# Reordering of the next chunk's z, bc and r jobs over the sixteen state steps, with the shared PSUM bank table, in a hand-synchronised Mamba and FP4 feed-forward pipeline

A Trainium2 kernel in raw Bass, reviewed for correctness before it was run.

## The reference

~~~python
import numpy as np
import jax
import jax.numpy as jnp
def _softmax(x, axis=-1):
    return jax.nn.softmax(x, axis=axis)
def _gelu(x):
    return jax.nn.gelu(x, approximate=True)
def _silu(x):
    return jax.nn.silu(x)
def _sigmoid(x):
    return jax.nn.sigmoid(x)
def _layernorm(x, axis=-1, eps=1e-05):
    m = jnp.mean(x, axis=axis, keepdims=True)
    v = jnp.var(x, axis=axis, keepdims=True)
    return (x - m) / jnp.sqrt(v + eps)
def _scatter_add(tgt, idx, src, axis=0):
    return tgt.at[idx].add(src)
def _segment_sum(src, seg, n):
    return jax.ops.segment_sum(src, seg, n)
kernel_name = 'mk_seq_postln_d1_jaxref_r8_e93d8a'
def setup_inputs(seed: int=0):
    np.random.seed(seed)
    _w = jnp.asarray
    def _L0_attn_setup():
        import jax, jax.numpy as jnp
        import numpy as np
        from jax import lax
        D_MODEL, D_STATE, D_CONV, EXPAND = (128, 16, 4, 2)
        D_INNER = D_MODEL * EXPAND
        B, L = (2, 256)
        def _silu(v):
            return v * jax.nn.sigmoid(v)
        def _forward(x, W_in, conv_w, conv_b, W_x, A_log, D_param, dt_bias, W_out):
            Bb, Ll, _ = x.shape
            xz = x @ W_in
            x_branch, z = jnp.split(xz, 2, axis=-1)
            xc = lax.conv_general_dilated(x_branch.transpose(0, 2, 1), conv_w, window_strides=(1,), padding=[(D_CONV - 1, 0)], dimension_numbers=('NCH', 'OIH', 'NCH'), feature_group_count=D_INNER)
            xc = _silu(xc + conv_b[None, :, None]).transpose(0, 2, 1)
            ssm = xc @ W_x
            B_par = ssm[..., :D_STATE]
            C_par = ssm[..., D_STATE:2 * D_STATE]
            dt = jax.nn.softplus(ssm[..., -1:] + dt_bias[None, None, :])
            A = -jnp.exp(A_log)
            def step(h, inp):
                xt, dtt, Bt, Ct = inp
                dA = jnp.exp(dtt[:, :, None] * A[None])
                h = h * dA + (dtt * xt)[:, :, None] * Bt[:, None, :]
                y = jnp.einsum('bds,bs->bd', h, Ct)
                return (h, y)
            h0 = jnp.zeros((Bb, D_INNER, D_STATE), dtype=x.dtype)
            xs = (xc.transpose(1, 0, 2), dt.transpose(1, 0, 2), B_par.transpose(1, 0, 2), C_par.transpose(1, 0, 2))
            _, ys = lax.scan(step, h0, xs)
            y = ys.transpose(1, 0, 2)
            y = y + xc * D_param[None, None, :]
            y = y * _silu(z)
            return y @ W_out
        key = jax.random.key(seed)
        ks = jax.random.split(key, 8)
        x = jax.random.normal(ks[0], (B, L, D_MODEL), dtype=jnp.float32)
        W_in = jax.random.normal(ks[1], (D_MODEL, 2 * D_INNER), dtype=jnp.float32) / np.sqrt(D_MODEL)
        conv_w = jax.random.normal(ks[2], (D_INNER, 1, D_CONV), dtype=jnp.float32) / np.sqrt(D_CONV)
        conv_b = jax.random.normal(ks[3], (D_INNER,), dtype=jnp.float32) * 0.01
        W_x = jax.random.normal(ks[4], (D_INNER, 2 * D_STATE + 1), dtype=jnp.float32) / np.sqrt(D_INNER)
        A_log = jnp.log(jnp.broadcast_to(jnp.arange(1, D_STATE + 1, dtype=jnp.float32)[None, :], (D_INNER, D_STATE)))
        D_param = jnp.ones((D_INNER,), dtype=jnp.float32)
        dt_bias = jax.random.normal(ks[5], (D_INNER,), dtype=jnp.float32) * 0.1
        W_out = jax.random.normal(ks[6], (D_INNER, D_MODEL), dtype=jnp.float32) / np.sqrt(D_INNER)
        return {'x': x, 'W_in': W_in, 'conv_w': conv_w, 'conv_b': conv_b, 'W_x': W_x, 'A_log': A_log, 'D_param': D_param, 'dt_bias': dt_bias, 'W_out': W_out}
    _L0_attn_in = _L0_attn_setup()
    def _L0_ffn_setup():
        import jax, jax.numpy as jnp
        import numpy as np
        BLOCK = 16
        _GRID = jnp.array([0.0, 0.5, 1.0, 1.5, 2.0, 3.0, 4.0, 6.0], dtype=jnp.float32)
        _MID = jnp.array([0.25, 0.75, 1.25, 1.75, 2.5, 3.5, 5.0], dtype=jnp.float32)
        def fp4_quant_dequant(x):
            shape = x.shape
            xb = x.reshape(shape[:-1] + (shape[-1] // BLOCK, BLOCK))
            scale = jnp.max(jnp.abs(xb), axis=-1, keepdims=True) / 6.0
            scale = jnp.maximum(scale, jnp.float32(1e-12))
            xn = xb / scale
            idx = jnp.searchsorted(_MID, jnp.abs(xn))
            q = _GRID[idx] * jnp.sign(xn) * scale
            return q.reshape(shape)
        def fp4_linear(x, w):
            xq = fp4_quant_dequant(x)
            wq = fp4_quant_dequant(w)
            return jnp.einsum('bsk,nk->bsn', xq, wq)
        key = jax.random.key(seed)
        k1, k2, k3, k4 = jax.random.split(key, 4)
        H, I = (128, 352)
        x = jax.random.normal(k1, (4, 512, H), dtype=jnp.float32)
        w_gate = jax.random.normal(k2, (I, H), dtype=jnp.float32) * 0.02
        w_up = jax.random.normal(k3, (I, H), dtype=jnp.float32) * 0.02
        w_down = jax.random.normal(k4, (H, I), dtype=jnp.float32) * 0.02
        return {'x': x, 'w_gate': w_gate, 'w_up': w_up, 'w_down': w_down}
    _L0_ffn_in = _L0_ffn_setup()
    _d = {'L0_attn_x': _L0_attn_in['x'], 'L0_attn_W_in': _L0_attn_in['W_in'], 'L0_attn_conv_w': _L0_attn_in['conv_w'], 'L0_attn_conv_b': _L0_attn_in['conv_b'], 'L0_attn_W_x': _L0_attn_in['W_x'], 'L0_attn_A_log': _L0_attn_in['A_log'], 'L0_attn_D_param': _L0_attn_in['D_param'], 'L0_attn_dt_bias': _L0_attn_in['dt_bias'], 'L0_attn_W_out': _L0_attn_in['W_out'], 'L0_ffn_w_gate': _L0_ffn_in['w_gate'], 'L0_ffn_w_up': _L0_ffn_in['w_up'], 'L0_ffn_w_down': _L0_ffn_in['w_down']}
    _x0 = _d['L0_attn_x']
    _d['L0_attn_x'] = jax.random.normal(jax.random.fold_in(jax.random.key(seed), 1), (2, 2048, 128), dtype=_x0.dtype)
    del _x0
    return _d
def reference(L0_attn_x, L0_attn_W_in, L0_attn_conv_w, L0_attn_conv_b, L0_attn_W_x, L0_attn_A_log, L0_attn_D_param, L0_attn_dt_bias, L0_attn_W_out, L0_ffn_w_gate, L0_ffn_w_up, L0_ffn_w_down):
    def _L0_attn_ref(x, W_in, conv_w, conv_b, W_x, A_log, D_param, dt_bias, W_out):
        import jax, jax.numpy as jnp
        import numpy as np
        from jax import lax
        D_MODEL, D_STATE, D_CONV, EXPAND = (128, 16, 4, 2)
        D_INNER = D_MODEL * EXPAND
        B, L = (2, 256)
        def _silu(v):
            return v * jax.nn.sigmoid(v)
        def _forward(x, W_in, conv_w, conv_b, W_x, A_log, D_param, dt_bias, W_out):
            Bb, Ll, _ = x.shape
            xz = x @ W_in
            x_branch, z = jnp.split(xz, 2, axis=-1)
            xc = lax.conv_general_dilated(x_branch.transpose(0, 2, 1), conv_w, window_strides=(1,), padding=[(D_CONV - 1, 0)], dimension_numbers=('NCH', 'OIH', 'NCH'), feature_group_count=D_INNER)
            xc = _silu(xc + conv_b[None, :, None]).transpose(0, 2, 1)
            ssm = xc @ W_x
            B_par = ssm[..., :D_STATE]
            C_par = ssm[..., D_STATE:2 * D_STATE]
            dt = jax.nn.softplus(ssm[..., -1:] + dt_bias[None, None, :])
            A = -jnp.exp(A_log)
            def step(h, inp):
                xt, dtt, Bt, Ct = inp
                dA = jnp.exp(dtt[:, :, None] * A[None])
                h = h * dA + (dtt * xt)[:, :, None] * Bt[:, None, :]
                y = jnp.einsum('bds,bs->bd', h, Ct)
                return (h, y)
            h0 = jnp.zeros((Bb, D_INNER, D_STATE), dtype=x.dtype)
            xs = (xc.transpose(1, 0, 2), dt.transpose(1, 0, 2), B_par.transpose(1, 0, 2), C_par.transpose(1, 0, 2))
            _, ys = lax.scan(step, h0, xs)
            y = ys.transpose(1, 0, 2)
            y = y + xc * D_param[None, None, :]
            y = y * _silu(z)
            return y @ W_out
        return _forward(x, W_in, conv_w, conv_b, W_x, A_log, D_param, dt_bias, W_out)
    def _L0_ffn_ref(x, w_gate, w_up, w_down):
        import jax, jax.numpy as jnp
        import numpy as np
        BLOCK = 16
        _GRID = jnp.array([0.0, 0.5, 1.0, 1.5, 2.0, 3.0, 4.0, 6.0], dtype=jnp.float32)
        _MID = jnp.array([0.25, 0.75, 1.25, 1.75, 2.5, 3.5, 5.0], dtype=jnp.float32)
        def fp4_quant_dequant(x):
            shape = x.shape
            xb = x.reshape(shape[:-1] + (shape[-1] // BLOCK, BLOCK))
            scale = jnp.max(jnp.abs(xb), axis=-1, keepdims=True) / 6.0
            scale = jnp.maximum(scale, jnp.float32(1e-12))
            xn = xb / scale
            idx = jnp.searchsorted(_MID, jnp.abs(xn))
            q = _GRID[idx] * jnp.sign(xn) * scale
            return q.reshape(shape)
        def fp4_linear(x, w):
            xq = fp4_quant_dequant(x)
            wq = fp4_quant_dequant(w)
            return jnp.einsum('bsk,nk->bsn', xq, wq)
        gate = fp4_linear(x, w_gate)
        y = fp4_linear(x, w_up)
        h = jax.nn.silu(gate) * y
        return fp4_linear(h, w_down)
    x = L0_attn_x
    x = _layernorm(x + _L0_attn_ref(x, L0_attn_W_in, L0_attn_conv_w, L0_attn_conv_b, L0_attn_W_x, L0_attn_A_log, L0_attn_D_param, L0_attn_dt_bias, L0_attn_W_out), axis=-1)
    x = _layernorm(x + _L0_ffn_ref(x, L0_ffn_w_gate, L0_ffn_w_up, L0_ffn_w_down), axis=-1)
    return x
_drawn_inputs = setup_inputs
def setup_inputs(seed=0):
    import zlib
    import numpy as np
    out = dict(_drawn_inputs(seed))
    spreads = {'L0_attn_D_param': (1.0, 0.2)}
    factors = {'L0_attn_conv_b': 8.0,
     'L0_attn_dt_bias': 2.754,
     'L0_ffn_w_gate': 5.719,
     'L0_ffn_w_up': 5.584,
     'L0_ffn_w_down': 5.606}
    for name, (base, spread) in spreads.items():
        noise = np.random.default_rng([zlib.crc32(name.encode()), seed]).standard_normal(out[name].shape)
        drawn = base * np.exp(spread * noise) if base else spread * noise
        out[name] = jnp.asarray(drawn.astype(out[name].dtype))
    for name, factor in factors.items():
        out[name] = (out[name] * factor).astype(out[name].dtype)
    return out
~~~

## The kernel before

This version deadlocked:

~~~text
DeadlockException: Deadlock detected!
simulate(): machine quiescent with 27 timeline(s) still parked — deadlock:
  core 0 I-1850: parked on SemWait { wait: SyncWait { sync_type: semaphore, id: 106, ant_name: Some("x_turned"), wait_mode: sem_ge_imm, wait_value: Some(2), wait_reg: None }, receive_overhead_ns: 8 }
  core 0 I-1851: parked on DeviceAcquire { device: Engine { engine: Activation, component: WAIT_STAGE }, role: OTHER, parts: DeviceParts { mask: 65535, mode: 0 } }
  core 0 I-1852: parked on DeviceAcquire { device: Engine { engine: Activation, component: WAIT_STAGE }, role: OTHER, parts: DeviceParts { mask: 65535, mode: 0 } }
  core 0 I-1854: parked on DeviceAcquire { device: Engine { engine: Activation, component: WAIT_STAGE }, role: OTHER, parts: DeviceParts { mask: 65535, mode: 0 } }
  core 0 I-1856: parked on DeviceAcquire { device: Engine { engine: Activation, component: WAIT_STAGE }, role: OTHER, parts: DeviceParts { mask: 65535, mode: 0 } }
  core 0 I-1857: parked on DeviceAcquire { device: Engine { engine: Activation, component: WAIT_STAGE }, role: OTHER, parts: DeviceParts { mask: 65535, mode: 0 } }
  core 0 I-1858: parked on DeviceAcquire { device: Engine { engine: Activation, component: WAIT_STAGE }, role: OTHER, parts: DeviceParts { mask: 65535, mode: 0 } }
  core 0 I-1860: parked on DeviceAcquire { device: Engine { engine: Activation, component: WAIT_STAGE }, role: OTHER, parts: DeviceParts { mask: 65535, mode: 0 } }
[cut]
~~~

~~~python
from contextlib import ExitStack
import concourse.bass as bass
from concourse import mybir
F32 = mybir.dt.float32
BF16 = mybir.dt.bfloat16
I32 = mybir.dt.int32
ALU = mybir.AluOpType
ACT = mybir.ActivationFunctionType
AX_X = mybir.AxisListType.X
P = 128
T = 512
TT = T // P
DM = 128
NH = 2
DI = NH * P
NS = 16
NTAP = 4
HALO = NTAP - 1
FI = 352
FJ = -(-FI // P)
FP = FJ * P
QB = 16
XBLK = TT * DM // QB
HBLK = TT * FI // QB
WCOLS = 2 * FP + FI
EPS = 1e-5
SOFTPLUS_CUT = 30.0
EXPONENT = 0x7F800000
HALF_BIT = 0x00400000
MAGIC = float(2 ** 22)
SHRINK = 1.0 + 2.0 ** -22
N_DECAY, N_DRIVE, N_H, N_CROW, N_PROD = 4, 2, 4, 4, 4
VEC_STATES = (3, 7, 11)
POOL_STATES = tuple(s for s in range(NS) if s not in VEC_STATES)
LOOK = 2
class Chunk:
    def __init__(self, block, side):
        self.block, self.side = block, side
        self.i = block * 2 + side
    def next(self):
        return Chunk(self.block, 1) if self.side == 0 else Chunk(self.block + 1, 0)
    def prev(self):
        return Chunk(self.block - 1, 1) if self.side == 0 else Chunk(self.block, 0)
def first_chunk(c):
    return isinstance(c.i, int) and c.i == 0
def at_least(eng, sem, value):
    if isinstance(value, int) and value <= 0:
        return
    eng.wait_ge(sem, value)
def mamba_ffn_program(nc, x, W_in, conv_w, conv_b, W_x, A_log, D_param, dt_bias, W_out,
                      w_gate, w_up, w_down, eye, selector, out):
    n_seq, seq_len, _ = x.shape
    n_chunks = n_seq * seq_len // T
    assert n_seq == 2 and seq_len % T == 0 and n_chunks % 2 == 0
    ctx = ExitStack()
    with ctx:
        def sb(name, shape, dt=F32):
            return ctx.enter_context(nc.sbuf_tensor(name, shape, dt))
        def bank(name):
            return ctx.enter_context(nc.psum_tensor(name, [P, T], F32))
        def sem(name):
            return ctx.enter_context(nc.semaphore(name))
        ident = sb("ident", [P, P])
        sel = sb("sel", [3 * 2 * NS, 2 * NS, P], BF16)
        w_in = sb("w_in", [P, 2 * DI])
        taps_bc = sb("taps_bc", [P, DI, NTAP])
        w_conv = sb("w_conv", [P, NTAP, DI])
        conv_bias = sb("conv_bias", [P, NH])
        w_x = sb("w_x", [P, NH, 2 * NS + 1])
        w_dt = sb("w_dt", [P, NH, P])
        a_neg = sb("a_neg", [P, NH, NS])
        d_skip = sb("d_skip", [P, NH])
        dt_b = sb("dt_b", [P, NH])
        w_out = sb("w_out", [P, NH, DM])
        w_raw = sb("w_raw", [P, WCOLS])
        w_quant = sb("w_quant", [P, 3 * FP])
        gate_t = sb("gate_t", [P, FP])
        up_t = sb("up_t", [P, FP])
        down_t = sb("down_t", [P, FJ, DM])
        minus_half = sb("minus_half", [P, TT])
        eps = sb("eps", [P, TT])
        x_rows = sb("x_rows", [P, 2, TT, DM])
        x_t = sb("x_t", [P, 2, HALO + T])
        xc = sb("xc", [P, 2, NH, T])
        silu_z = sb("silu_z", [P, 2, NH, T])
        bc_rest = sb("bc_rest", [2 * NS, T])
        bc_mid = sb("bc_mid", [2 * NS, T], BF16)
        bc_parts = sb("bc_parts", [3 * 2 * NS, 2, T], BF16)
        dt_in = sb("dt_in", [P, NH, T])
        dt_e = sb("dt_e", [P, NH, T])
        dt = sb("dt", [P, 2, NH, T])
        u = sb("u", [P, 2, NH, T])
        decay = sb("decay", [P, N_DECAY, NH, T])
        drive = sb("drive", [P, N_DRIVE, NH, T])
        h = sb("h", [P, N_H, NH, T])
        c_row = sb("c_row", [P, N_CROW, T])
        prod = sb("prod", [P, N_PROD, NH, T])
        state = sb("state", [P, 2, NH, NS])
        y_gated = sb("y_gated", [P, NH, T])
        x_res = sb("x_res", [P, TT, DM])
        s_rows = sb("s_rows", [P, TT, DM])
        stats = sb("stats", [P, TT, 6])
        wait_carrier = sb("wait_carrier", [P, 1])
        mean_var = sb("mean_var", [P, TT, 2])
        rstd = sb("rstd", [P, TT])
        x1 = sb("x1", [P, TT, DM])
        q_scale = sb("q_scale", [P, HBLK])
        q_inv = sb("q_inv", [P, HBLK])
        q_n = sb("q_n", [P, TT * FI])
        q_m = sb("q_m", [P, TT * FI])
        x1_q = sb("x1_q", [P, TT, DM])
        x1_qt = sb("x1_qt", [P, T])
        gate = sb("gate", [P, TT, FI])
        hid = sb("hid", [P, TT, FI])
        hid_q = sb("hid_q", [P, TT, FP])
        hid_qt = sb("hid_qt", [P, TT, FJ, P])
        out_rows = sb("out_rows", [P, TT, DM])
        b_bank = [bank(f"b_bank{i}") for i in range(2)]
        c_bank = bank("c_bank")
        y_bank = [bank(f"y_bank{i}") for i in range(NH)]
        w_bank = [bank(f"w_bank{i}") for i in range(3)]
        loaded = sem("loaded")
        ws_pool = sem("ws_pool")
        ws_vec = sem("ws_vec")
        ws_act = sem("ws_act")
        ws_pe = sem("ws_pe")
        x_in = sem("x_in")
        x_turned = sem("x_turned")
        halo_moved = sem("halo_moved")
        xt_ready = sem("xt_ready")
        conv_done = sem("conv_done")
        xc_ready = sem("xc_ready")
        z_done = sem("z_done")
        z_ready = sem("z_ready")
        bc_done = sem("bc_done")
        bc_hi = sem("bc_hi")
        bc_r1 = sem("bc_r1")
        bc_mi = sem("bc_mi")
        bc_ready = sem("bc_ready")
        r_done = sem("r_done")
        v_ready = sem("v_ready")
        v_cut = sem("v_cut")
        sp_exp = sem("sp_exp")
        sp_ln = sem("sp_ln")
        dt_ready = sem("dt_ready")
        u_ready = sem("u_ready")
        b_rep = sem("b_rep")
        c_rep = sem("c_rep")
        c_ready = sem("c_ready")
        decay_ready = sem("decay_ready")
        drive_ready = sem("drive_ready")
        h_ready = sem("h_ready")
        state_kept = sem("state_kept")
        pool_prod = sem("pool_prod")
        vec_prod = sem("vec_prod")
        summed = sem("summed")
        y_out = sem("y_out")
        y_ready = sem("y_ready")
        xr_in = sem("xr_in")
        o_done = sem("o_done")
        res1 = sem("res1")
        bn1 = sem("bn1")
        mv1 = sem("mv1")
        var1 = sem("var1")
        rstd1 = sem("rstd1")
        x1_ready = sem("x1_ready")
        qx = sem("qx")
        qx_turned = sem("qx_turned")
        qxt_ready = sem("qxt_ready")
        gate_done = sem("gate_done")
        up_done = sem("up_done")
        gate_ready = sem("gate_ready")
        hid_ready = sem("hid_ready")
        qh = sem("qh")
        qh_turned = sem("qh_turned")
        qht_ready = sem("qht_ready")
        down_done = sem("down_done")
        res2 = sem("res2")
        bn2 = sem("bn2")
        mv2 = sem("mv2")
        var2 = sem("var2")
        rstd2 = sem("rstd2")
        rows_ready = sem("rows_ready")
        stored = sem("stored")
        def steps(c, s):
            return c.i * NS + (s + 1)
        def prod_wait(eng, c, s):
            if s in VEC_STATES:
                at_least(eng, vec_prod, c.i * len(VEC_STATES) + VEC_STATES.index(s) + 1)
            else:
                at_least(eng, pool_prod, c.i * len(POOL_STATES) + POOL_STATES.index(s) + 1)
        def back(c, s, n):
            s -= n
            while s < 0:
                c, s = c.prev(), s + NS
            if isinstance(c.i, int) and c.i < 0:
                return None
            return c, s
        def ahead(c, s, n):
            s += n
            while s >= NS:
                c, s = c.next(), s - NS
            return c, s
        JOBS = [
            ("turn_x", 1, "A", xt_ready, 1, 1),
            ("out_proj", 0, "C", res1, 1, 1),
            ("conv0", 2, "A", xc_ready, NH, 1),
            ("conv1", 0, "A", xc_ready, NH, 2),
            ("turn_qx", 1, "C", qxt_ready, 1, 1),
            ("bc", 2, "A", bc_r1, 1, 1),
            ("r", 0, "A", v_ready, 1, 1),
            ("gate0", 1, "C", gate_ready, TT, 1),
            ("gate1", 2, "C", gate_ready, TT, 2),
            ("up0", 0, "C", hid_ready, TT, 1),
            ("up1", 1, "C", hid_ready, TT, 2),
            ("gate2", 2, "C", gate_ready, TT, 3),
            ("gate3", 0, "C", gate_ready, TT, 4),
            ("up2", 1, "C", hid_ready, TT, 3),
            ("up3", 2, "C", hid_ready, TT, 4),
            ("z0", 0, "A", z_ready, NH, 1),
            ("z1", 1, "A", z_ready, NH, 2),
            ("turn_qh0", 2, "C", qht_ready, TT, 1),
            ("turn_qh1", 0, "C", qht_ready, TT, 2),
            ("turn_qh2", 1, "C", qht_ready, TT, 3),
            ("turn_qh3", 2, "C", qht_ready, TT, 4),
            ("down", 0, "C", res2, 1, 1),
        ]
        def take_bank(pe, name, k):
            at = [j[0] for j in JOBS].index(name)
            _, b, stage, *_ = JOBS[at]
            for other in "AC":
                shift = {("A", "A"): 0, ("C", "C"): 0, ("A", "C"): -2, ("C", "A"): 2}[stage, other]
                for back_by in range(1, len(JOBS) + 1):
                    j = JOBS[(at - back_by) % len(JOBS)]
                    if j[1] == b and j[2] == other:
                        wrapped = 1 if at - back_by < 0 else 0
                        index = k.i + (shift - wrapped)
                        if not (isinstance(index, int) and (index < 0 or index >= n_chunks)):
                            at_least(pe, j[3], (index + 1) * j[4] if wrapped else index * j[4] + j[5])
                        break
            return w_bank[b]
        def run(eng, body):
            body(Chunk(-1, 1), 1, False, False)
            body(Chunk(0, 0), 2, True, False)
            with eng.Fori(0, n_chunks // 2 - 2, 1) as j:
                body(Chunk(j, 1), 2, True, True)
                body(Chunk(j + 1, 0), 2, True, True)
            body(Chunk(n_chunks // 2 - 2, 1), 2, True, True)
            body(Chunk(n_chunks // 2 - 1, 0), 1, True, True)
            body(Chunk(n_chunks // 2 - 1, 1), 0, True, True)
            body(Chunk(n_chunks // 2, 0), 0, False, True)
        n_loads = 15
        block = ctx.enter_context(nc.Block())
        @block.sync
        def _(sp):
            def load(dst, src, slow=False):
                sp.dma_start(dst, src, allow_slow_non_contiguous=slow).then_inc(loaded, 16)
            def load_rows(k):
                at_least(sp, x_turned, k.i - 1)
                sp.dma_start(x_rows[:, k.side], rows_of(x, k)).then_inc(x_in, 16)
            def rows_of(t, k):
                return t[k.side, bass.ds(k.block * T, T), :].rearrange("(t p) d -> p t d", p=P)
            load_rows(Chunk(0, 0))
            load(ident[:, :], eye)
            load(w_in[:, :], W_in)
            load(taps_bc[:, :, :], conv_w.rearrange("d o k -> o d k").broadcast_to([P, DI, NTAP]))
            load(conv_bias[:, :], conv_b.rearrange("(h p) -> p h", p=P), slow=True)
            load(w_x[:, :, :], W_x.rearrange("(h p) n -> p h n", p=P))
            load(dt_b[:, :], dt_bias.rearrange("(h p) -> p h", p=P), slow=True)
            load(a_neg[:, :, :], A_log.rearrange("(h p) n -> p h n", p=P))
            load(d_skip[:, :], D_param.rearrange("(h p) -> p h", p=P), slow=True)
            load(sel[:, :, :], selector)
            load(w_out[:, :, :], W_out.rearrange("(h p) n -> p h n", p=P))
            load(w_raw[:, 2 * FP:WCOLS], w_down)
            at_least(sp, ws_pool, 1)
            full = FI // P * P
            for n, w in enumerate((w_gate, w_up)):
                load(w_raw[:, n * FP:n * FP + full].rearrange("p (j d) -> p j d", d=DM),
                     w[0:full, :].rearrange("(j p) d -> p j d", p=P))
                sp.dma_start(w_raw[0:FI - full, n * FP + full:(n + 1) * FP], w[full:FI, :]).then_inc(loaded, 16)
            load_rows(Chunk(0, 1))
            def body(c, A, B, C):
                m = c.prev()
                if C:
                    at_least(sp, res1, m.i)
                    sp.dma_start(x_res[:, :, :], rows_of(x, m)).then_inc(xr_in, 16)
                n2 = c.next().next()
                if A == 2:
                    load_rows(n2)
                if C:
                    at_least(sp, rows_ready, m.i + 1)
                    sp.dma_start(rows_of(out, m), out_rows[:, :, :]).then_inc(stored, 16)
            run(sp, body)
            sp.wait_ge(stored, 16 * n_chunks)
        @block.tensor
        def _(pe):
            mm, turn = nc.tensor.matmul, nc.tensor.transpose
            pe.wait_ge(loaded, 16 * n_loads)
            pe.wait_ge(ws_pool, 6)
            pe.wait_ge(ws_vec, SETUP_Q)
            for n in range(3):
                for j in range(FJ):
                    last = turn(w_bank[n][:, j * P:(j + 1) * P],
                                w_quant[:, (n * FJ + j) * P:(n * FJ + j + 1) * P], ident[:, :])
                last.then_inc(ws_pe, 1)
            def turn_x(k):
                at_least(pe, x_in, (k.i + 1) * 16)
                b = take_bank(pe, "turn_x", k)
                for t in range(TT):
                    last = turn(b[:, t * P:(t + 1) * P], x_rows[:, k.side, t], ident[:, :])
                last.then_inc(x_turned, 1)
            def conv(k, half, taps):
                if taps[0] == 0:
                    take_bank(pe, f"conv{half}", k)
                    at_least(pe, xt_ready, k.i + 1)
                b = w_bank[[j[1] for j in JOBS if j[0] == f"conv{half}"][0]]
                for tap in taps:
                    last = mm(b[:, :], w_conv[:, tap, half * P:(half + 1) * P], x_t[:, k.side, tap:tap + T],
                              start=tap == 0, stop=tap == NTAP - 1)
                if taps[-1] == NTAP - 1:
                    last.then_inc(conv_done, 1)
            def z(k, half):
                b = take_bank(pe, f"z{half}", k)
                mm(b[:, :], w_in[:, DI + half * P:DI + (half + 1) * P], x_t[:, k.side, HALO:HALO + T],
                   start=True, stop=True).then_inc(z_done, 1)
            def bc(k):
                b = take_bank(pe, "bc", k)
                at_least(pe, xc_ready, (k.i + 1) * NH)
                for half in range(NH):
                    last = mm(b[0:2 * NS, :], w_x[:, half, 0:2 * NS], xc[:, k.side, half],
                              start=half == 0, stop=half == NH - 1)
                last.then_inc(bc_done, 1)
            def r(k):
                b = take_bank(pe, "r", k)
                for half in range(NH):
                    last = mm(b[:, :], w_dt[:, half], xc[:, k.side, half], start=half == 0, stop=half == NH - 1)
                last.then_inc(r_done, 1)
            def rows(c, s):
                if s == 0:
                    at_least(pe, bc_ready, c.i + 1)
                if p := back(c, s, 2):
                    at_least(pe, drive_ready, steps(*p))
                mm(b_bank[s % 2][:, :], sel[:, s], bc_parts[:, c.side], start=True, stop=True).then_inc(b_rep, 1)
                if p := back(c, s, 1):
                    at_least(pe, c_ready, steps(*p))
                mm(c_bank[:, :], sel[:, NS + s], bc_parts[:, c.side], start=True, stop=True).then_inc(c_rep, 1)
            def add(c, s):
                if s == 0:
                    at_least(pe, y_out, c.i * NH)
                prod_wait(pe, c, s)
                for half in range(NH):
                    last = mm(y_bank[half][:, :], ident[:, :], prod[:, ring_of["prod"](c, s), half],
                              start=s == 0, stop=s == NS - 1)
                last.then_inc(summed, 1)
            def out_proj(m):
                b = take_bank(pe, "out_proj", m)
                at_least(pe, y_ready, m.i + 1)
                for t in range(TT):
                    for half in range(NH):
                        last = mm(b[:, t * P:(t + 1) * P], y_gated[:, half, t * P:(t + 1) * P], w_out[:, half],
                                  start=half == 0, stop=half == NH - 1)
                last.then_inc(o_done, 1)
            def turn_qx(m):
                b = take_bank(pe, "turn_qx", m)
                at_least(pe, qx, (m.i + 1) * QSTEPS)
                for t in range(TT):
                    last = turn(b[:, t * P:(t + 1) * P], x1_q[:, t], ident[:, :])
                last.then_inc(qx_turned, 1)
            def ffn(m, name, t):
                w, done = {"gate": (gate_t, gate_done), "up": (up_t, up_done)}[name]
                b = take_bank(pe, f"{name}{t}", m)
                at_least(pe, qxt_ready, m.i + 1)
                mm(b[:, 0:FI], x1_qt[:, t * P:(t + 1) * P], w[:, 0:FI], start=True, stop=True).then_inc(done, 1)
            def turn_qh(m, t):
                b = take_bank(pe, f"turn_qh{t}", m)
                at_least(pe, qh, (m.i + 1) * QSTEPS)
                for j in range(FJ):
                    last = turn(b[:, j * P:(j + 1) * P], hid_q[:, t, j * P:(j + 1) * P], ident[:, :])
                last.then_inc(qh_turned, 1)
            def down(m):
                b = take_bank(pe, "down", m)
                for t in range(TT):
                    at_least(pe, qht_ready, m.i * TT + t + 1)
                    for j in range(FJ):
                        last = mm(b[:, t * P:(t + 1) * P], hid_qt[:, t, j], down_t[:, j],
                                  start=j == 0, stop=j == FJ - 1)
                last.then_inc(down_done, 1)
            pe.wait_ge(ws_act, 2 + 3)
            def body(c, A, B, C):
                n, m = c.next(), c.prev()
                for s in range(NS):
                    if B:
                        if s == 0 and first_chunk(c):
                            for first in range(LOOK):
                                rows(c, first)
                        if s + LOOK < NS or A:
                            rows(*ahead(c, s, LOOK))
                        add(c, s)
                    if A:
                        if s == 0: turn_x(n)
                    if C:
                        if s == 0: out_proj(m)
                    if A:
                        if s == 1: conv(n, 0, (0, 1))
                        if s == 2: conv(n, 0, (2, 3))
                        if s == 3: conv(n, 1, (0, 1))
                        if s == 4: conv(n, 1, (2, 3))
                    if C:
                        if s == 4: turn_qx(m)
                    if A:
                        if s == 5: bc(n)
                        if s == 6: r(n)
                    if C:
                        if s == 6: ffn(m, "gate", 0); ffn(m, "gate", 1)
                        if s == 7: ffn(m, "up", 0); ffn(m, "up", 1)
                        if s == 8: ffn(m, "gate", 2); ffn(m, "gate", 3)
                        if s == 9: ffn(m, "up", 2); ffn(m, "up", 3)
                    if A:
                        if s == 10: z(n, 0)
                        if s == 11: z(n, 1)
                    if C:
                        if s == 13:
                            for t in range(TT):
                                turn_qh(m, t)
                        if s == 14: down(m)
            run(pe, body)
        @block.scalar
        def _(act):
            fn = nc.scalar.activation
            act.wait_ge(loaded, 16 * n_loads)
            fn(a_neg[:, :, :], a_neg[:, :, :], ACT.Exp).then_inc(ws_act, 1)
            act.wait_ge(ws_act, 1)
            nc.scalar.mul(a_neg[:, :, :], a_neg[:, :, :], -1.0).then_inc(ws_act, 1)
            act.wait_ge(ws_act, 2)
            act.wait_ge(ws_vec, SETUP_VEC)
            act.wait_ge(ws_pe, 3)
            nc.scalar.copy(gate_t[:, :], w_bank[0][:, 0:FP]).then_inc(ws_act, 1)
            nc.scalar.copy(up_t[:, :], w_bank[1][:, 0:FP]).then_inc(ws_act, 1)
            nc.scalar.copy(down_t[:, :, :], w_bank[2][:, 0:FP].rearrange("p (j d) -> p j d", d=DM)).then_inc(ws_act, 1)
            bank_of = {j[0]: w_bank[j[1]] for j in JOBS}
            def keep_x(k):
                at_least(act, conv_done, (k.i - 1) * NH)
                at_least(act, z_done, (k.i - 1) * NH)
                at_least(act, xt_ready, k.i - 1)
                nc.scalar.copy(x_t[:, k.side, 0:HALO], x_t[:, k.side, T:T + HALO]).then_inc(halo_moved, 1)
                at_least(act, halo_moved, k.i + 1)
                at_least(act, x_turned, k.i + 1)
                nc.scalar.copy(x_t[:, k.side, HALO:HALO + T], bank_of["turn_x"][:, :]).then_inc(xt_ready, 1)
            def silu_x(k, half):
                at_least(act, conv_done, k.i * NH + half + 1)
                at_least(act, y_out, (k.i - 1) * NH)
                at_least(act, u_ready, k.i - 1)
                fn(xc[:, k.side, half], bank_of[f"conv{half}"][:, :], ACT.Silu,
                   bias=conv_bias[:, half:half + 1]).then_inc(xc_ready, 1)
            def silu_of_z(k, half):
                at_least(act, z_done, k.i * NH + half + 1)
                at_least(act, y_ready, k.i - 1)
                fn(silu_z[:, k.side, half], bank_of[f"z{half}"][:, :], ACT.Silu).then_inc(z_ready, 1)
            def first_part(k):
                at_least(act, bc_done, k.i + 1)
                if not (isinstance(k.i, int) and k.i < 2):
                    at_least(act, c_rep, (k.i - 1) * NS)
                    at_least(act, b_rep, (k.i - 1) * NS)
                nc.scalar.copy(bc_parts[0:2 * NS, k.side], bank_of["bc"][0:2 * NS, :]).then_inc(bc_hi, 1)
            def dt_raw(k):
                at_least(act, r_done, k.i + 1)
                at_least(act, dt_ready, k.i)
                for half in range(NH):
                    last = fn(dt_in[:, half], bank_of["r"][:, :], ACT.Identity, bias=dt_b[:, half:half + 1])
                last.then_inc(v_ready, 1)
            def second_part(k):
                at_least(act, bc_r1, k.i + 1)
                at_least(act, bc_ready, k.i)
                nc.scalar.copy(bc_mid[:, :], bc_rest[:, :]).then_inc(bc_mi, 1)
                nc.scalar.copy(bc_parts[2 * NS:4 * NS, k.side], bc_rest[:, :]).then_inc(bc_mi, 1)
            def softplus(k):
                at_least(act, v_cut, k.i + 1)
                fn(dt_e[:, :, :], dt_e[:, :, :], ACT.Exp).then_inc(sp_exp, 1)
                at_least(act, sp_exp, k.i + 1)
                fn(dt_e[:, :, :], dt_e[:, :, :], ACT.Ln, bias=1.0).then_inc(sp_ln, 1)
            def step(c, s):
                if s == 0:
                    at_least(act, dt_ready, c.i + 1)
                if p := back(c, s, N_DECAY):
                    at_least(act, h_ready, steps(*p))
                for half in range(NH):
                    last = fn(decay[:, ring_of["decay"](c, s), half], dt[:, c.side, half], ACT.Exp,
                              scale=a_neg[:, half, s:s + 1])
                last.then_inc(decay_ready, 1)
                at_least(act, c_rep, steps(c, s))
                if p := back(c, s, N_CROW):
                    prod_wait(act, *p)
                nc.scalar.copy(c_row[:, ring_of["c_row"](c, s)], c_bank[:, :]).then_inc(c_ready, 1)
                if p := back(c, s, 1):
                    keep_state(*p)
            def keep_state(c, s):
                at_least(act, h_ready, steps(c, s))
                nc.scalar.copy(state[:, c.side, :, s], h[:, ring_of["h"](c, s), :, T - 1]).then_inc(state_kept, 1)
            def silu_gate(m, t):
                at_least(act, gate_done, m.i * TT + t + 1)
                at_least(act, hid_ready, m.i * TT)
                fn(gate[:, t], bank_of[f"gate{t}"][:, 0:FI], ACT.Silu).then_inc(gate_ready, 1)
            def keep_qx(m):
                at_least(act, qx_turned, m.i + 1)
                at_least(act, up_done, m.i * TT)
                nc.scalar.copy(x1_qt[:, :], bank_of["turn_qx"][:, :]).then_inc(qxt_ready, 1)
            def keep_qh(m, t):
                at_least(act, qh_turned, m.i * TT + t + 1)
                at_least(act, down_done, m.i)
                nc.scalar.copy(hid_qt[:, t], bank_of[f"turn_qh{t}"][:, 0:FP].rearrange("p (j q) -> p j q", q=P)
                               ).then_inc(qht_ready, 1)
            def body(c, A, B, C):
                n, m = c.next(), c.prev()
                for s in range(NS):
                    if B:
                        step(c, s)
                        if s == NS - 1 and not A:
                            keep_state(c, s)
                    if A and s == 0: keep_x(n)
                    if A and s == 4:
                        silu_x(n, 0); silu_x(n, 1)
                    if C and s == 5: keep_qx(m)
                    if A and s == 6:
                        first_part(n); dt_raw(n)
                    if C and s == 7:
                        silu_gate(m, 0); silu_gate(m, 1)
                    if A and s == 8:
                        second_part(n); softplus(n)
                    if C and s == 9:
                        silu_gate(m, 2); silu_gate(m, 3)
                    if A and s == 11:
                        silu_of_z(n, 0); silu_of_z(n, 1)
                    if C and s == 14:
                        for t in range(TT):
                            keep_qh(m, t)
            run(act, body)
        @block.vector
        def _(vec):
            V = nc.vector
            def quantise(q, base, src, blocks, dst_view, wait_src):
                width = blocks * QB
                n_ = q_n[:, 0:width]
                m_ = q_m[:, 0:width]
                by_block = lambda t: t.rearrange("p (b k) -> p b k", k=QB)
                spread = lambda t: t[:, 0:blocks].unsqueeze(2).broadcast_to([P, blocks, QB])
                def part1():
                    wait_src()
                    V.tensor_reduce(q_scale[:, 0:blocks], by_block(src), AX_X, ALU.max,
                                    apply_absolute_value=True).then_inc(q, 1)
                    at_least(vec, q, base + 1)
                    V.tensor_scalar(q_scale[:, 0:blocks], q_scale[:, 0:blocks], 1.0 / 6.0, 1e-12,
                                    ALU.mult, ALU.max).then_inc(q, 1)
                    at_least(vec, q, base + 2)
                    V.tensor_scalar(q_inv[:, 0:blocks], q_scale[:, 0:blocks], SHRINK, None,
                                    ALU.mult).then_inc(q, 1)
                    at_least(vec, q, base + 3)
                    V.reciprocal(q_inv[:, 0:blocks], q_inv[:, 0:blocks]).then_inc(q, 1)
                    at_least(vec, q, base + 4)
                    V.tensor_tensor(by_block(n_), by_block(src), spread(q_inv), ALU.mult).then_inc(q, 1)
                def part2():
                    at_least(vec, q, base + 5)
                    V.tensor_scalar(m_.bitcast(I32), n_.bitcast(I32), EXPONENT, HALF_BIT,
                                    ALU.bitwise_and, ALU.bitwise_or).then_inc(q, 1)
                    at_least(vec, q, base + 6)
                    V.tensor_scalar(m_, m_, 1.5, MAGIC, ALU.max, ALU.mult).then_inc(q, 1)
                    at_least(vec, q, base + 7)
                    V.tensor_tensor(n_, n_, m_, ALU.add).then_inc(q, 1)
                def part3():
                    at_least(vec, q, base + 8)
                    V.tensor_tensor(n_, n_, m_, ALU.subtract).then_inc(q, 1)
                    at_least(vec, q, base + 9)
                    dst, shape = dst_view
                    V.tensor_tensor(dst, shape(n_), shape_scale(q_scale, blocks, shape), ALU.mult).then_inc(q, 1)
                return part1, part2, part3
            def shape_scale(t, blocks, shape):
                return t[:, 0:blocks].unsqueeze(2).broadcast_to([P, blocks, QB]) if shape is by_blocks else \
                    t[:, 0:blocks].rearrange("p (t b) -> p t b", t=TT).unsqueeze(3).broadcast_to(
                        [P, TT, blocks // TT, QB])
            def by_blocks(t):
                return t.rearrange("p (b k) -> p b k", k=QB)
            def by_tiles(t):
                return t.rearrange("p (t b k) -> p t b k", t=TT, k=QB)
            V.memset(state[:, :, :, :], 0.0).then_inc(ws_vec, 1)
            V.memset(x_t[:, :, T:T + HALO], 0.0).then_inc(ws_vec, 1)
            V.memset(hid_q[:, :, :], 0.0).then_inc(ws_vec, 1)
            vec.wait_ge(ws_pool, 2)
            assert SETUP_0 == 3
            dst = (w_quant[:, 0:WCOLS].rearrange("p (b k) -> p b k", k=QB), by_blocks)
            for part in quantise(ws_vec, SETUP_0, w_raw[:, :], WCOLS // QB, dst,
                                 lambda: vec.wait_ge(loaded, 16 * n_loads)):
                part()
            def drive_step(c, s):
                if s == 0:
                    at_least(vec, u_ready, c.i + 1)
                at_least(vec, b_rep, steps(c, s))
                if p := back(c, s, N_DRIVE):
                    at_least(vec, h_ready, steps(*p))
                row = b_bank[s % 2][:, :].unsqueeze(1).broadcast_to([P, NH, T])
                V.tensor_tensor(drive[:, ring_of["drive"](c, s)], u[:, c.side], row, ALU.mult).then_inc(drive_ready, 1)
            def scan_step(c, s):
                at_least(vec, decay_ready, steps(c, s))
                at_least(vec, drive_ready, steps(c, s))
                if p := back(c, s, N_H):
                    prod_wait(vec, *p)
                    at_least(vec, state_kept, steps(*p))
                for half in range(NH):
                    last = V.tensor_tensor_scan(h[:, ring_of["h"](c, s), half], decay[:, ring_of["decay"](c, s), half],
                                                drive[:, ring_of["drive"](c, s), half],
                                                state[:, c.side, half, s:s + 1], ALU.mult, ALU.add)
                last.then_inc(h_ready, 1)
            def weigh(c, s):
                at_least(vec, c_ready, steps(c, s))
                at_least(vec, h_ready, steps(c, s))
                if p := back(c, s, N_PROD):
                    at_least(vec, summed, steps(*p))
                row = c_row[:, ring_of["c_row"](c, s)].unsqueeze(1).broadcast_to([P, NH, T])
                V.tensor_tensor(prod[:, ring_of["prod"](c, s)], h[:, ring_of["h"](c, s)], row,
                                ALU.mult).then_inc(vec_prod, 1)
            def bc_rest1(k):
                at_least(vec, bc_done, k.i + 1)
                at_least(vec, bc_hi, k.i + 1)
                at_least(vec, bc_mi, k.i * 2)
                V.tensor_tensor(bc_rest[:, :], bank_of["bc"][0:2 * NS, :], bc_parts[0:2 * NS, k.side],
                                ALU.subtract).then_inc(bc_r1, 1)
            def third_part(k):
                at_least(vec, bc_mi, (k.i + 1) * 2)
                V.tensor_tensor(bc_parts[4 * NS:6 * NS, k.side], bc_rest[:, :], bc_mid[:, :],
                                ALU.subtract).then_inc(bc_ready, 1)
            def cut(k):
                at_least(vec, v_ready, k.i + 1)
                at_least(vec, dt_ready, k.i)
                V.tensor_scalar(dt_e[:, :, :], dt_in[:, :, :], SOFTPLUS_CUT, None, ALU.min).then_inc(v_cut, 1)
            def softplus(k):
                at_least(vec, sp_ln, k.i + 1)
                if not (isinstance(k.i, int) and k.i < 2):
                    at_least(vec, decay_ready, (k.i - 1) * NS)
                V.tensor_tensor(dt[:, k.side], dt_in[:, :, :], dt_e[:, :, :], ALU.max).then_inc(dt_ready, 1)
            def dt_times_x(k):
                at_least(vec, dt_ready, k.i + 1)
                at_least(vec, xc_ready, (k.i + 1) * NH)
                if not (isinstance(k.i, int) and k.i < 2):
                    at_least(vec, drive_ready, (k.i - 1) * NS)
                V.tensor_tensor(u[:, k.side], dt[:, k.side], xc[:, k.side], ALU.mult).then_inc(u_ready, 1)
            def y_from_psum(m):
                at_least(vec, summed, (m.i + 1) * NS)
                at_least(vec, o_done, m.i)
                for half in range(NH):
                    V.scalar_tensor_tensor(y_gated[:, half], xc[:, m.side, half], d_skip[:, half:half + 1],
                                           y_bank[half][:, :], ALU.mult, ALU.add).then_inc(y_out, 1)
                at_least(vec, y_out, (m.i + 1) * NH)
                at_least(vec, z_ready, (m.i + 1) * NH)
                V.tensor_tensor(y_gated[:, :, :], y_gated[:, :, :], silu_z[:, m.side], ALU.mult).then_inc(y_ready, 1)
            def norm_stats(m, bank_name, done, other, other_ready, res, bn, mv):
                at_least(vec, done, m.i + 1)
                other_ready()
                V.tensor_tensor(s_rows[:, :, :], bank_of[bank_name][:, :].rearrange("p (t d) -> p t d", d=DM),
                                other[:, :, :], ALU.add).then_inc(res, 1)
                at_least(vec, res, m.i + 1)
                for t in range(TT):
                    V.bn_stats(stats[:, t], s_rows[:, t]).then_inc(bn, 1)
                at_least(vec, bn, (m.i + 1) * TT)
                V.memset(wait_carrier[:, :], 0.0)
                for t in range(TT):
                    V.bn_aggr(mean_var[:, t], stats[:, t]).then_inc(mv, 1)
            def norm(m, rstd_sem, dst, done, free):
                at_least(vec, rstd_sem, m.i + 1)
                free()
                for t in range(TT):
                    last = V.tensor_scalar(dst[:, t], s_rows[:, t], mean_var[:, t, 0:1], rstd[:, t:t + 1],
                                           ALU.subtract, ALU.mult)
                last.then_inc(done, 1)
            def hidden(m, t):
                at_least(vec, up_done, m.i * TT + t + 1)
                at_least(vec, gate_ready, m.i * TT + t + 1)
                V.tensor_tensor(hid[:, t], gate[:, t], bank_of[f"up{t}"][:, 0:FI], ALU.mult).then_inc(hid_ready, 1)
            bank_of = {j[0]: w_bank[j[1]] for j in JOBS}
            def body(c, A, B, C):
                n, m = c.next(), c.prev()
                if C:
                    y_from_psum(m)
                    x_parts = quantise(qx, m.i * QSTEPS, x1[:, :, :].rearrange("p t d -> p (t d)"), XBLK,
                                       (x1_q[:, :, :].rearrange("p t d -> p (t d)").rearrange("p (b k) -> p b k", k=QB),
                                        by_blocks),
                                       lambda: at_least(vec, x1_ready, m.i + 1))
                    h_parts = quantise(qh, m.i * QSTEPS, hid[:, :, :].rearrange("p t f -> p (t f)"), HBLK,
                                       (hid_q[:, :, 0:FI].rearrange("p t (b k) -> p t b k", k=QB), by_tiles),
                                       lambda: (at_least(vec, hid_ready, (m.i + 1) * TT),
                                                at_least(vec, qh_turned, m.i * TT)))
                for s in range(NS):
                    if B:
                        if s == 0 and first_chunk(c):
                            drive_step(c, 0)
                        if s + 1 < NS or A:
                            drive_step(*ahead(c, s, 1))
                        scan_step(c, s)
                        if s - 1 in VEC_STATES:
                            weigh(c, s - 1)
                    if C and s == 1:
                        norm_stats(m, "out_proj", o_done, x_res, lambda: at_least(vec, xr_in, (m.i + 1) * 16),
                                   res1, bn1, mv1)
                    if C and s == 3:
                        norm(m, rstd1, x1, x1_ready, lambda: at_least(vec, res2, m.i))
                        for part in x_parts:
                            if part is x_parts[2]:
                                at_least(vec, qx_turned, m.i)
                            part()
                    if A and s == 6: bc_rest1(n)
                    if A and s == 7: cut(n)
                    if C and s == 8:
                        hidden(m, 0); hidden(m, 1)
                    if A and s == 9: third_part(n)
                    if A and s == 9: softplus(n)
                    if A and s == 10: dt_times_x(n)
                    if C and s == 10:
                        hidden(m, 2); hidden(m, 3)
                        h_parts[0]()
                    if C and s == 11: h_parts[1]()
                    if C and s == 12: h_parts[2]()
                    if C and s == 15:
                        norm_stats(m, "down", down_done, x1, lambda: None, res2, bn2, mv2)
                        norm(m, rstd2, out_rows, rows_ready, lambda: at_least(vec, stored, m.i * 16))
            run(vec, body)
        @block.gpsimd
        def _(pool):
            G = nc.gpsimd
            G.memset(w_raw[:, 0:2 * FP], 0.0).then_inc(ws_pool, 1)
            G.memset(w_quant[:, :], 0.0).then_inc(ws_pool, 1)
            G.memset(minus_half[:, :], -0.5).then_inc(ws_pool, 1)
            G.memset(eps[:, :], EPS).then_inc(ws_pool, 1)
            pool.wait_ge(loaded, 16 * n_loads)
            for tap in range(NTAP):
                last = G.tensor_tensor(w_conv[:, tap], w_in[:, 0:DI], taps_bc[:, :, tap], ALU.mult)
            last.then_inc(ws_pool, 1)
            for half in range(NH):
                last = G.tensor_copy(w_dt[:, half], w_x[:, half, 2 * NS:2 * NS + 1].broadcast_to([P, P]))
            last.then_inc(ws_pool, 1)
            def weigh(c, s):
                at_least(pool, c_ready, steps(c, s))
                at_least(pool, h_ready, steps(c, s))
                if p := back(c, s, N_PROD):
                    at_least(pool, summed, steps(*p))
                row = c_row[:, ring_of["c_row"](c, s)].unsqueeze(1).broadcast_to([P, NH, T])
                G.tensor_tensor(prod[:, ring_of["prod"](c, s)], h[:, ring_of["h"](c, s)], row,
                                ALU.mult).then_inc(pool_prod, 1)
            def inverse_deviation(m, mv, var, done):
                at_least(pool, mv, (m.i + 1) * TT)
                G.tensor_tensor(rstd[:, :], mean_var[:, :, 1], eps[:, :], ALU.add).then_inc(var, 1)
                at_least(pool, var, m.i + 1)
                G.tensor_tensor(rstd[:, :], rstd[:, :], minus_half[:, :], ALU.pow).then_inc(done, 1)
            pool.wait_ge(ws_pool, 6)
            def body(c, A, B, C):
                m = c.prev()
                for s in range(NS):
                    if B and s in POOL_STATES:
                        weigh(c, s)
                    if C and s == 1: inverse_deviation(m, mv1, var1, rstd1)
                    if C and s == 15: inverse_deviation(m, mv2, var2, rstd2)
            run(pool, body)
QSTEPS = 10
SETUP_0 = 3
SETUP_VEC = SETUP_0
SETUP_Q = SETUP_0 + QSTEPS
RINGS = {"decay": N_DECAY, "drive": N_DRIVE, "h": N_H, "c_row": N_CROW, "prod": N_PROD}
ring_of = {name: (lambda c, s, n=n: s % n) for name, n in RINGS.items()}
_INS = ["L0_attn_x", "L0_attn_W_in", "L0_attn_conv_w", "L0_attn_conv_b", "L0_attn_W_x", "L0_attn_A_log",
        "L0_attn_D_param", "L0_attn_dt_bias", "L0_attn_W_out", "L0_ffn_w_gate", "L0_ffn_w_up", "L0_ffn_w_down"]
def kernel(**inputs):
    import ml_dtypes
    import numpy as np
    from concourse import bacc
    from concourse.bass_utils import run_bass_kernel_spmd
    nc = bacc.Bacc("TRN2", target_bir_lowering=False, num_devices=1)
    arrays, args = {}, []
    def give(name, a):
        arrays[name] = np.ascontiguousarray(a)
        args.append(nc.dram_tensor(name, a.shape, mybir.dt.from_np(a.dtype), kind="ExternalInput").ap())
    for name in _INS:
        give(f"in_{name}", np.asarray(inputs[name]))
    rows = 2 * NS
    give("eye", np.eye(P, dtype=np.float32))
    pick = np.tile(np.eye(rows, dtype=np.float32), (3, 1))
    give("selector", np.repeat(pick[:, :, None], P, axis=2).astype(ml_dtypes.bfloat16))
    shape = inputs["L0_attn_x"].shape
    out = nc.dram_tensor("out", shape, F32, kind="ExternalOutput").ap()
    mamba_ffn_program(nc, *args, out)
    r = run_bass_kernel_spmd(nc, [arrays], core_ids=[0])
    return r.results[0]["out"]
~~~

## The change

The kernel runs three chunks at once: the scan of chunk c, the front end of c+1 (`A`) and the output and feed-forward part of c-1 (`C`). The change moves `z` ahead of `bc` and `r` on the tensor engine and updates `JOBS`, so that `take_bank` derives the new bank hand-over waits. The scalar and vector jobs move to steps where their inputs have already been produced. In particular `keep_x` goes from step 0 to step 1, because the tensor engine reaches `turn_x` only after the scalar engine has copied C row 1.

~~~diff
--- before.py
+++ after.py
@@ -206,20 +206,20 @@
             ("out_proj", 0, "C", res1, 1, 1),
             ("conv0", 2, "A", xc_ready, NH, 1),
             ("conv1", 0, "A", xc_ready, NH, 2),
             ("turn_qx", 1, "C", qxt_ready, 1, 1),
-            ("bc", 2, "A", bc_r1, 1, 1),
-            ("r", 0, "A", v_ready, 1, 1),
+            ("z0", 2, "A", z_ready, NH, 1),
+            ("z1", 0, "A", z_ready, NH, 2),
             ("gate0", 1, "C", gate_ready, TT, 1),
             ("gate1", 2, "C", gate_ready, TT, 2),
             ("up0", 0, "C", hid_ready, TT, 1),
             ("up1", 1, "C", hid_ready, TT, 2),
             ("gate2", 2, "C", gate_ready, TT, 3),
             ("gate3", 0, "C", gate_ready, TT, 4),
             ("up2", 1, "C", hid_ready, TT, 3),
             ("up3", 2, "C", hid_ready, TT, 4),
-            ("z0", 0, "A", z_ready, NH, 1),
-            ("z1", 1, "A", z_ready, NH, 2),
+            ("bc", 0, "A", bc_r1, 1, 1),
+            ("r", 1, "A", v_ready, 1, 1),
             ("turn_qh0", 2, "C", qht_ready, TT, 1),
             ("turn_qh1", 0, "C", qht_ready, TT, 2),
             ("turn_qh2", 1, "C", qht_ready, TT, 3),
             ("turn_qh3", 2, "C", qht_ready, TT, 4),
@@ -407,18 +407,16 @@
                         if s == 4: conv(n, 1, (2, 3))
                     if C:
                         if s == 4: turn_qx(m)
                     if A:
-                        if s == 5: bc(n)
-                        if s == 6: r(n)
+                        if s == 5: z(n, 0); z(n, 1)
                     if C:
                         if s == 6: ffn(m, "gate", 0); ffn(m, "gate", 1)
                         if s == 7: ffn(m, "up", 0); ffn(m, "up", 1)
                         if s == 8: ffn(m, "gate", 2); ffn(m, "gate", 3)
                         if s == 9: ffn(m, "up", 2); ffn(m, "up", 3)
                     if A:
-                        if s == 10: z(n, 0)
-                        if s == 11: z(n, 1)
+                        if s == 10: bc(n); r(n)
                     if C:
                         if s == 13:
                             for t in range(TT):
                                 turn_qh(m, t)
@@ -515,22 +513,22 @@
                     if B:
                         step(c, s)
                         if s == NS - 1 and not A:
                             keep_state(c, s)
-                    if A and s == 0: keep_x(n)
-                    if A and s == 4:
+                    if A and s == 1: keep_x(n)
+                    if C and s == 5: keep_qx(m)
+                    if A and s == 5:
                         silu_x(n, 0); silu_x(n, 1)
-                    if C and s == 5: keep_qx(m)
                     if A and s == 6:
-                        first_part(n); dt_raw(n)
+                        silu_of_z(n, 0); silu_of_z(n, 1)
                     if C and s == 7:
                         silu_gate(m, 0); silu_gate(m, 1)
-                    if A and s == 8:
-                        second_part(n); softplus(n)
                     if C and s == 9:
                         silu_gate(m, 2); silu_gate(m, 3)
                     if A and s == 11:
-                        silu_of_z(n, 0); silu_of_z(n, 1)
+                        first_part(n); dt_raw(n)
+                    if A and s == 12: second_part(n)
+                    if A and s == 13: softplus(n)
                     if C and s == 14:
                         for t in range(TT):
                             keep_qh(m, t)
             run(act, body)
@@ -703,20 +701,21 @@
                         for part in x_parts:
                             if part is x_parts[2]:
                                 at_least(vec, qx_turned, m.i)
                             part()
-                    if A and s == 6: bc_rest1(n)
-                    if A and s == 7: cut(n)
                     if C and s == 8:
                         hidden(m, 0); hidden(m, 1)
-                    if A and s == 9: third_part(n)
-                    if A and s == 9: softplus(n)
-                    if A and s == 10: dt_times_x(n)
                     if C and s == 10:
                         hidden(m, 2); hidden(m, 3)
                         h_parts[0]()
+                    if A and s == 11: bc_rest1(n)
                     if C and s == 11: h_parts[1]()
+                    if A and s == 12: cut(n)
                     if C and s == 12: h_parts[2]()
+                    if A and s == 13: third_part(n)
+                    if A and s == 14:
+                        softplus(n)
+                        dt_times_x(n)
                     if C and s == 15:
                         norm_stats(m, "down", down_done, x1, lambda: None, res2, bn2, mv2)
                         norm(m, rstd2, out_rows, rows_ready, lambda: at_least(vec, stored, m.i * 16))
             run(vec, body)
~~~

## The check

The check is the build for the chip, then a run in the instruction-level simulator with its race detector on. The run must end, and the outputs must be finite and agree with the reference within bounds. The ways it can end:

A. it passes
B. a data race: two accesses to the same memory (SBUF, PSUM or DRAM) that nothing orders, a PSUM bank conflict among them
C. a semaphore race: a wait that different increments can meet, or an increment or clear that is not ordered with a wait and can change what the wait sees
D. deadlock or hang: instructions wait on each other for ever, whether the build finds the cycle, the simulator stops, or the run times out
E. NaN or inf turns up in an output or on the way
F. wrong values: finite, but they differ from the reference by more than the check allows
G. a read of memory that was never written or still holds another tile's data, or an access out of bounds
H. the build refuses the kernel: no space, an operand or instruction that the hardware rules do not allow, or a check of the builder such as low-precision accumulation
I. the chip stops the program with an error

## The review, before the run

**Old stall.** PE runs `rows(c, s+2)` before its step-s jobs, and the C matmul there waits for `c_ready(c, s+1)`. Any PE job of step s therefore follows ACT's `step(c, s+1)`. `keep_x` at ACT step 0 waited for `turn_x` while `turn_x` sat behind `c_ready(0,1)`. With `if A and s == 1: keep_x(n)` that edge is gone.

**Deadlock, all pairs.** An ACT job fed by PE step s must sit at step s+1 or later.
- `turn_x` 0→1, conv 4→5, `turn_qx` 4→5, z 5→6.
- Gates 6→7 and 8→9, bc and r 10→11, `turn_qh` 13→14. All hold.

The ACT/DVE chain only moves forward:
- `first_part` and `dt_raw` (ACT 11) → `bc_rest1` (DVE 11) and `cut` (DVE 12).
- `second_part` (ACT 12) → `third_part` (DVE 13).
- ACT `softplus` 13 → DVE `softplus` and `dt_times_x` 14 → `drive_step(n,0)` 15.

`rows(n,0)` at PE 14 needs `bc_ready` from DVE 13. Its C half needs `c_ready(c,15)`, which lies behind `keep_qh` at ACT 14, fed by PE 13. `rows(n,1)` needs ACT `step(n,0)` of the next body, which needs `dt_ready` from DVE 14. No cycle.

`Add(c,7)` needs `weigh(c,7)` at DVE 8, which precedes `hidden(m,0)` there. `gate3` at PE 8 needs that `hidden`, fed by `up0` at PE 7. `r` at PE 10 needs `hid_ready >= 4m+3`, from DVE 10 after `up2` at PE 9. All are satisfiable.

**Banks.** PE issue order matches the new `JOBS`.
- Bank 0: out_proj, conv1, z1, up0, gate3, bc, turn_qh1, down.
- Bank 1: turn_x, turn_qx, gate0, up1, up2, r, turn_qh2.
- Bank 2: conv0, z0, gate1, gate2, up3, turn_qh0, turn_qh3.

Examples: z0 waits `xc_ready >= 2n+1`; bc waits `z_ready >= 2n+2` and `gate_ready >= 4m+4`; turn_qh2 waits `v_ready >= n+1`; the next out_proj waits `bc_r1 >= c+1` and `res2 >= m`. The bc bank is read by ACT and then DVE, ordered by `bc_hi`, and released by `bc_r1`.

No foreign group enters a bank while conv's split accumulation is open. That matters because the Trainium skill's PSUM page says a first matmul clears the written bits of its whole bank over the quadrants it writes.

**Edge bodies.** Body -1 runs A only and body 0 has no C; negative indices are skipped. In the first body of loop trip 0 the wrapped waits on C jobs evaluate to 0. In bodies 7 and 8 the A indices reach 8 and are skipped. Each bank's last user is a C job that already waited for A, so nothing is left uncovered.

**Buffers.**
- `xc`: `y_out >= 2(n-1)` and `u_ready`; PE's reads are covered by ACT's earlier `r_done` wait.
- `silu_z`: `y_ready >= n-1`, supplied by `y_from_psum(m)` at the start of the body.
- `bc_parts`: `b_rep`/`c_rep >= (n-1)*16`; `bc_mid`: `bc_ready`; `bc_rest`: `bc_mi`.
- `dt_in` and `dt_e`: `dt_ready`; `dt`: `decay_ready`; `u`: `drive_ready`.
- `x_t`: `conv_done` and `z_done`.
- The decay, drive, h, c_row and prod rings and `state` are untouched; each reuse has its wait.

**Counts.** Per chunk: `z_ready` 2, `bc_mi` 2, `bc_r1` 1, `v_ready` 1, `y_out` 2, `state_kept` 16. `loaded` has 15 DMAs. No engine's increments change order within a semaphore.

**Numerics, build and memory.** Apart from the PSUM banks of z, bc and r, no operand, shape or dtype changes. The zeroed halo, the padding of `hid_q` and the first `state` are still written in setup. Bank pressure stays at 2+1+2+3 = 8.

**Least trusted place.** `x_in` is one semaphore with up to two row loads in flight: `at_least(sp, x_turned, k.i - 1)` lets load k start before load k-1 lands. The skill's DMA page recommends one semaphore per in-flight slot. The change does not touch this, and the earlier run passed `turn_x(0)` under the same pattern without a report. The compute engines never reached the loop or the C stage in that run, so residual doubt lies there.

A 0.77, B 0.05, C 0.05, D 0.06, E 0.01, F 0.03, G 0.01, H 0.01, I 0.01

Forecast: A

## The result

The version failed with a semaphore race.

~~~text
SemaphoreRace: PE (I-205) waits for semaphore $105 x_in >= 32, which can be met by SP (I-69) (incremented it to 32) and also by SP (I-71) (incremented it to 48): on hardware the wait may pass after either.
~~~

## The repair

A later version passed the same check. Against the failing version:

~~~diff
--- before.py
+++ after.py
@@ -124,7 +124,7 @@
         ws_vec = sem("ws_vec")
         ws_act = sem("ws_act")
         ws_pe = sem("ws_pe")
-        x_in = sem("x_in")
+        x_in = [sem(f"x_in{i}") for i in range(2)]
         x_turned = sem("x_turned")
         halo_moved = sem("halo_moved")
         xt_ready = sem("xt_ready")
@@ -257,7 +257,7 @@
                 sp.dma_start(dst, src, allow_slow_non_contiguous=slow).then_inc(loaded, 16)
             def load_rows(k):
                 at_least(sp, x_turned, k.i - 1)
-                sp.dma_start(x_rows[:, k.side], rows_of(x, k)).then_inc(x_in, 16)
+                sp.dma_start(x_rows[:, k.side], rows_of(x, k)).then_inc(x_in[k.side], 16)
             def rows_of(t, k):
                 return t[k.side, bass.ds(k.block * T, T), :].rearrange("(t p) d -> p t d", p=P)
             load_rows(Chunk(0, 0))
@@ -304,7 +304,7 @@
                                 w_quant[:, (n * FJ + j) * P:(n * FJ + j + 1) * P], ident[:, :])
                 last.then_inc(ws_pe, 1)
             def turn_x(k):
-                at_least(pe, x_in, (k.i + 1) * 16)
+                at_least(pe, x_in[k.side], (k.block + 1) * 16)
                 b = take_bank(pe, "turn_x", k)
                 for t in range(TT):
                     last = turn(b[:, t * P:(t + 1) * P], x_rows[:, k.side, t], ident[:, :])
~~~

## Why

**Which instructions the tool names.** On SP, every `load_rows` call raises the one semaphore `x_in` by 16. `load_rows(Chunk(0, 0))` takes it to 16 and `load_rows(Chunk(0, 1))` takes it to 32. The body for chunk 0 runs with `A == 2`, so `n2 = c.next().next()` is `Chunk(1, 0)`, with `k.i` 2, and this third load takes it to 48. The increments to 32 and 48 in the message are therefore the loads of chunks 1 and 2.

The PE wait is `at_least(pe, x_in, (k.i + 1) * 16)` in `turn_x`. The value 32 means `k.i` is 1. That call is made in `body(Chunk(0, 0), 2, True, False)` at `s == 0`, before the loop.

**What is not ordered.** The guard in `load_rows` is `at_least(sp, x_turned, k.i - 1)`. For chunk 2 it asks for `x_turned >= 1`, which means `turn_x` of chunk 0 is done and side 0 of `x_rows` is free. It says nothing about whether chunk 1 has landed in side 1.

PE signals that turn before it reaches the wait for 32, so the loads of chunks 1 and 2 can both be in flight at that wait. A DMA's 16 is made of separate increments. With 16 from chunk 0, 15 from chunk 1 and 1 from chunk 2, the count is 32 while part of chunk 1 is missing. This is the ambiguity in the message: either load can meet the wait.

The pattern repeats on every trip. Load k is guarded by turn k-2, and the `res1` and `rows_ready` waits that SP passes in the loop do not show that load k-1 has landed, so nothing keeps loads k-1 and k from overlapping.

**Why it appeared now.** None of these lines is in the change. In the version before it, `keep_x(1)` stood at ACT step 0, ahead of `step(0, 1)`. By code order, PE had to get the C row of `rows(0, 2)` past `c_ready(0, 1)` before it came to `turn_x(1)`. ACT would produce that only after `keep_x(1)`, which the log shows parked on `x_turned` at 2. PE never reached the wait for 32. Moving `keep_x` to step 1 let the run reach a fault that was already there. The moves of z, bc and r, and the new `JOBS` order, play no part in it.

**The repair.** All three hunks belong together.
- `x_in` becomes two semaphores.
- A load raises `x_in[k.side]`.
- `turn_x` waits `(k.block + 1) * 16` on that side.

The next load on the same side is k+2. Its guard is `x_turned >= k+1`, which turn k supplies only after its own wait has passed. So one semaphore has at most one load in flight, and each target can be met by one load only. This cures the ambiguity and does not merely silence the check. The two loads may still overlap each other. The repaired version passed, and its diff holds nothing else.

**Not settled.** Whether the wait for 16 in `turn_x(0)` has the same weakness is left open here: chunk 1's load is issued with no wait on chunk 0's, but PE first waits for all 15 `loaded` DMAs, which SP issues behind chunk 0's load. Neither printed message reports it, and the evidence does not say why.

## On a chip

Yes, it can do harm: the Trainium skill's DMA page says that two DMAs in flight on one semaphore can satisfy a wait before the earlier one has landed, and reports stale partitions seen that way on trn2. Here `turn_x` would transpose rows of `x_rows` that are unwritten or left from two chunks before, giving wrong values without an error. How often the timing would allow it is not shown.

## The review in hindsight

The review found the right place and gave the right rule: "The skill's DMA page recommends one semaphore per in-flight slot." It then closed the doubt with "the earlier run passed `turn_x(0)` under the same pattern without a report", put C at 0.05 and forecast A.

That step assumed that silence at the wait for 16 covers the wait for 32. PE's `turn_x(1)` comes after `rows(0, 2)`, whose C half needs `c_ready(0, 1)`, and the review itself explained that the old version stalled there. The earlier run could say nothing about that wait. "The change does not touch this" was no defence either, because the change opened exactly this stretch of code to its first run.

The numbers were at hand. The guard on chunk 2's load is `x_turned >= 1`, which does not cover chunk 1's load, and 16 + 15 + 1 = 32. The counts paragraph checked totals for `loaded` but did not ask, for `x_in`, which increments could supply each intermediate target.

## What to carry to other kernels

When a change removes a deadlock, review the code behind the old stall as if it were new, including lines the diff leaves alone; the earlier run is no evidence for waits it never reached. For each semaphore that several DMAs raise and that is waited for before the last of them, find the guard on the next DMA that raises it, and check that this guard implies that the earlier target has already been waited for. A guard that frees the buffer of two loads ago does not show that the last load has landed, so give a double-buffered load one semaphore per buffer, or make each load wait until the last one has landed, and check the guards again.
